# A change to a kernel

A Trainium2 kernel in raw Bass. Each change is traced through the code before it is run; then its result is given, and at the end why.

## The inputs

From the reference program:

~~~python
kernel_name = 'mk_flamingo_gated_d4_seqx_r8_d970b9'
~~~

The reference program's inputs, by name, type and shape:

~~~text
x: float32 [4, 256, 256]
ctx_512: float32 [4, 256, 64]
g_xattn: float32 [4]
g_ffn: float32 [4]
L0_xattn_Wq: float32 [64, 64]
L0_xattn_Wk: float32 [64, 64]
L0_xattn_gamma_raw: float32 []
L0_ffn_gate_w: float32 [16, 256]
L0_ffn_w13: float32 [16, 352, 256]
L0_ffn_w2: float32 [16, 256, 176]
L0_ffn_sw13: float32 [704, 256]
L0_ffn_sw2: float32 [256, 352]
L1_xattn_Wq: float32 [2048, 256]
L1_xattn_w_kc_q: float32 [16, 128, 192]
L1_xattn_w_kc_kv: float32 [16, 128, 64]
L1_xattn_W_qr: float32 [16, 192, 64]
L1_xattn_W_kr: float32 [16, 64, 64]
L1_xattn_Wo: float32 [256, 2048]
L1_ffn_w1: float32 [704, 256]
L1_ffn_w2: float32 [704, 256]
L1_ffn_w3: float32 [256, 704]
L2_xattn_Wc: float32 [256, 256]
L2_xattn_bc: float32 [256]
L2_ffn_W_base: float32 [256, 256]
L2_ffn_b_base: float32 [256]
L2_ffn_W_router: float32 [8, 256]
L2_ffn_A_w: float32 [8, 8, 256]
L2_ffn_B_w: float32 [8, 256, 8]
L3_xattn_Wq: float32 [256, 256]
L3_xattn_Wkv_expand: float32 [512, 64]
L3_xattn_Wout: float32 [256, 256]
L3_ffn_Wr: float32 [256, 8]
L3_ffn_br: float32 [8]
L3_ffn_Wd: float32 [8, 256, 16]
L3_ffn_bd: float32 [8, 16]
L3_ffn_Wu: float32 [8, 16, 256]
L3_ffn_bu: float32 [8, 256]
~~~

## The kernel

This version passes the check below. Parts that the changes do not touch are left out, as marked.

~~~python
from contextlib import ExitStack
import concourse.bass as bass
from concourse import mybir
F32 = mybir.dt.float32
BF16 = mybir.dt.bfloat16
ACT = mybir.ActivationFunctionType
ALU = mybir.AluOpType
AX = mybir.AxisListType.X
P = 128
NB = 4
S = 256
D = 256
TILES = NB * S // P
NH = 16
DC = 64
# ... lines 16 to 28 left out
ROUNDS = 2 * NB
PAIRS = NH // 2
ITEMS = ROUNDS * PAIRS
# ... lines 32 to 40 left out
def causal(n):
    return n >= NB
def job(n):
    return ("lora", n - 1) if n <= NB else ("adapter", n - 1 - NB)
def normalised():
    order = []
    for b in range(NB):
        order += [("graph", b), ("moe", b)]
    order += [("latent", b) for b in range(NB)] + [("ternary", b) for b in range(NB)] + [("late", 0)]
    for n in range(ROUNDS + 1):
        if n + 1 < ROUNDS:
            order.append(("late", n + 1))
        if n:
            order.append(("job", n))
    return order
NORMALISED = normalised()
def after_moe(b):
    return NORMALISED.index(("moe", b + 1) if b + 1 < NB else ("latent", 0))
# ... lines 59 to 62 left out
def latent_fills():
    order = [(6, "kr", 0, 0), (4, "q", 0, 0), (5, "q", 0, 1), (0, "s", 0, 0), (4, "q", 0, 2), (5, "q", 0, 3),
             (2, "s", 0, 1), (7, "turn", 0, 0), (6, "kr", 1, 0)]
    order += [(4 + i % 2, "q", 0, i) for i in range(4, PAIRS1)]
    for n in range(ITEMS1 + 2):
        if n < ITEMS1:
            order.append((4, "t", n // PAIRS1, n % PAIRS1))
        if 1 <= n <= ITEMS1:
            order.append((6, "o", (n - 1) // PAIRS1, (n - 1) % PAIRS1))
        if n + 2 < ITEMS1:
            order.append((2 * (n % 2), "s", (n + 2) // PAIRS1, (n + 2) % PAIRS1))
        if n % PAIRS1 == TURN1_AT and n // PAIRS1 + 1 < NB:
            order.append((6, "turn", n // PAIRS1 + 1, 0))
        if n + Q_AHEAD < ITEMS1:
            order.append((6, "q", (n + Q_AHEAD) // PAIRS1, n % PAIRS1))
        if n >= 2 and (n - 2) % PAIRS1 == 0:
            order.append((7, "y", (n - 2) // PAIRS1, 0))
    return order
def heads_of(p):
    c, jj, e = p // 4, p // 2 % 2, p % 2
    return c, e, (2 * jj, 2 * jj + 1)
def late_fills():
# ... lines 85 to 120 stand in the diff
    order = [("fold", 0, k) for k in range(3)] + [("graph", 0, 0), ("fold", 0, 3), ("turn", -1, 0)]
    for b in range(NB):
        order += [("router", b, 0), ("combine", b, 0)]
        if b + 1 < NB:
            order += [("fold", b + 1, k) for k in range(4)] + [("graph", b + 1, 0)]
        else:
            order.append(("abs", 0, 0))
        order.append(("turn", b, 0))
    return [("moe",) + key for key in order]
def all_fills():
    banks = {k: ["start"] for k in range(8)}
    banks[7] += moe_fills()
    for phase in PHASES:
        if phase in ("latent", "late"):
            for bank, what, b, k in latent_fills() if phase == "latent" else late_fills():
                banks[bank].append((phase, what, b, k))
# ... lines 137 to 141 left out
def fills_before(phase, bank):
    for n, key in enumerate(BANK_FILLS[bank]):
        if key[0] in PHASES[PHASES.index(phase):]:
# ... lines 145 to 148 left out
def fill_at(phase, what, b, k=0):
    for bank, keys in BANK_FILLS.items():
        if (phase, what, b, k) in keys:
            return bank, keys.index((phase, what, b, k)) + 1
    raise KeyError((phase, what, b, k))
def build(nc, a, out):
    with ExitStack() as ctx:
# ... lines 156 to 159 left out
        PS = ctx.enter_context(nc.psum_tensor("PS", [P, 8, 512], F32))
# ... lines 161 to 173 left out
        TG = sb("TG", [P, 9])
# ... lines 175 to 219 left out
        for slot in range(2):
            cut = areas(arena, slot * 4352)
            fold_w.append([cut(P, 4, D), cut(96, 2, 4, P), cut(DC, 4, 192), cut(DC, 4, DC),
# ... lines 223 to 226 left out
        PR, PT = cut(P, 2, 1024), cut(P, 2, 1024)
# ... lines 228 to 230 left out
        PL, PLT = cut(P, 2, 1024), cut(P, 2, 1024)
        OTR, XJ = cut(P, 2, S), cut(P, 2, S)
# ... lines 233 to 261 left out
        bc_2, biasb_2 = cut(P, D), cut(P, D)
# ... lines 263 to 288 left out
        filled = [sem(f"bank_filled{k}") for k in range(8)]
        drained = [sem(f"bank_drained{k}") for k in range(8)]
# ... lines 291 to 310 left out
        mv_ready, rstd_ready, xn_ready = sem("mv_ready"), sem("rstd_ready"), sem("xn_ready")
# ... lines 312 to 325 left out
        def next_no(phase, b):
            return NORMALISED.index((phase, 0)) + b + 1
        N_FIRST = 3
        @block.sync
        def _(sp):
# ... lines 331 to 368 left out
            for dst, name in ((half_rows, "half_rows"), (KG, "keys_2"), (VG, "values_2"), (wo_2, "wo_2"),
                              (bc_2, "bc_2"), (wb_2, "wb_2"), (ra_2, "ra_2"), (bt_2, "bt_2"),
                              (biasb_2, "biasb_2"), (wq_3, "wq_3"), (wk_3, "wk_3"), (wv_3, "wv_3"),
# ... lines 372 to 375 left out
            for b in range(NB):
                bank, value = fill_at("late", "job_y", NB + 1 + b)
# ... lines 378 to 382 left out
        def _(pool):
            def rstd(n, first=False):
                pool.wait_ge(mv_ready, n + 1)
                if not first:
                    pool.wait_ge(xn_ready, n)
# ... lines 388 to 431 left out
            for n in range(NORMALISED.index(("late", 1)), len(NORMALISED)):
                rstd(n)
        @block.scalar
        def _(act):
# ... lines 436 to 445 left out
            act.activation(TG[:, 0:8], gates[:, 0:8], ACT.Tanh)
            act.activation(TG[:, 8:9], gates[:, 8:9], ACT.Tanh, scale=0.5).then_inc(gates_ready, 1)
# ... lines 448 to 453 left out
            def evacuate(phase, what, b, k, *copies):
                bank, value = fill_at(phase, what, b, k)
                act.wait_ge(filled[bank], value)
                for dst, src in copies:
                    last = act.activation(dst, src, ACT.Copy)
                last.then_inc(drained[bank], 1)
            def fold_out(n, k):
# ... lines 461 to 464 left out
                evacuate("moe", "fold", n, k, (dst, src))
# ... lines 466 to 472 left out
            xt_out(fill_at("moe", "turn", -1)[1], 0)
            for b in range(NB):
# ... lines 475 to 480 left out
                for c in range(PAIRS0):
# ... lines 482 to 493 left out
                    if c == 1:
                        evacuate("moe", "combine", b, 0, (CT[p][:, :], PS[:, 7, 0:P].bitcast(BF16)))
# ... lines 496 to 500 left out
                    if c == TURN_AT:
                        xt_out(fill_at("moe", "turn", b)[1], 1 - p)
            def keys_out(j):
                bank, _ = fill_at("latent", "kr", j)
                evacuate("latent", "kr", j, 0, (KR[:, 2 * j * S:(2 * j + 2) * S], PS[:, bank, :]))
            def query_out(m):
                b, i = m // PAIRS1, m % PAIRS1
                bank, _ = fill_at("latent", "q", b, i)
                evacuate("latent", "q", b, i, (qT1[:, m % (2 * PAIRS1), :], PS[:, bank, 0:S]))
            def latent_turned(b):
                bank, value = fill_at("latent", "turn", b)
# ... lines 512 to 525 left out
            def turned_out(n):
# ... lines 527 to 529 left out
                evacuate("latent", "t", n // PAIRS1, n % PAIRS1,
                         (PT[:, n % 2, :].rearrange("p (e s) -> p e s", e=2), PS[:, 4:6, :]))
            def outputs_out(n):
                evacuate("latent", "o", n // PAIRS1, n % PAIRS1, (OT1[:, n % 2, :], PS[:, 6, 0:S]))
# ... lines 534 to 571 left out
            def late_queries(r):
                what = "q" if causal(r) else "turn"
                bank, value = fill_at("late", what, r)
                act.wait_ge(filled[bank], value)
                masked_out(r, PS[:, bank, :].rearrange("p (c s) -> p c s", c=2)).then_inc(drained[bank], 1)
            def late_values(r):
                bank, value = fill_at("late", "v", r)
                act.wait_ge(filled[bank], value)
                act.wait_ge(pads_set, 2)
                rows = PS[:, bank, :].rearrange("p (n e d) -> p n e d", e=2, d=16)
                slots = VC[r % 2].rearrange("p t f -> p (t f)").rearrange("p (n w) -> p n w", w=64)
                for e in range(2):
                    last = act.activation(slots[:, :, 48 * e:48 * e + 16], rows[:, :, e, :], ACT.Copy)
                last.then_inc(drained[bank], 1)
            def late_exponents(n):
# ... lines 587 to 593 stand in the diff
                    for i in range(2):
                        k, w = 2 * x + i, P if causal(r) and i == 0 else S
                        h = i * NH + 2 * p + x
                        last = act.activation(PL[:, n % 2, k * S:k * S + w], PS[:, bank + x, i * S:i * S + w],
                                              ACT.Exp, bias=NML[:, n % 2, k:k + 1],
                                              accum_out=DENL[:, r % 2, h:h + 1])
                last.then_inc(drained[bank], 1)
# ... lines 601 to 608 stand in the diff
                    last = act.activation(EX[:, i, 0:E3], LG[:, i, 0:E3], ACT.Exp, bias=NMAX[:, i:i + 1],
                                          accum_out=Z[:, i:i + 1])
                last.then_inc(exp_ready, 1)
            def job_mixed(r):
                if job(r)[0] == "lora":
                    evacuate("late", "job_mixed", r, 0, (HWT[:, :], PS[:, 7, 0:S]))
                else:
                    evacuate("late", "job_mixed", r, 0, (HWT[:, :], PS[:, 7, 0:S]),
                             (WT[0:E3, :], PS[0:E3, 7, S:2 * S]))
            def job_turned(r):
                evacuate("late", "job_turn", r, 0, (XJ, PS[:, 7, :].rearrange("p (c s) -> p c s", c=2)))
            act.wait_ge(drained[7], fills_before("late", 7))
            act.wait_ge(late_loaded, LATE)
            masked_out(0, XT[0][:, :, :]).then_inc(queries_ready, 1)
            late_exponents(0)
            late_exponents(1)
# ... lines 625 to 635 stand in the diff
                    else:
# ... lines 637 to 656 stand in the diff
        @block.vector
        def _(dve):
            done = [0, 0]
            parts = [0]
            def part():
# ... lines 662 to 664 left out
            def start(at_):
                done[0], done[1] = at_, 0
# ... lines 667 to 680 left out
            def stats(b):
                link(dve.bn_stats(BN[:, 0, :], X[:, b * 2, :]))
                link(dve.bn_stats(BN[:, 1, :], X[:, b * 2 + 1, :]))
                part()
                dve.bn_aggr(MV[:, 0, :], BN[:, 0, :])
                dve.bn_aggr(MV[:, 1, :], BN[:, 1, :]).then_inc(mv_ready, 1)
            def normalise(n, b, used, bank=7):
                dve.wait_ge(rstd_ready, n + 1)
                if used is not None:
                    dve.wait_ge(filled[bank], used)
                for i in range(2):
                    last = dve.tensor_scalar(XN[:, i, :], X[:, b * 2 + i, :], MV[:, i, 0:1], RS[:, i:i + 1],
                                             ALU.subtract, ALU.mult)
                last.then_inc(xn_ready, 1)
# ... lines 695 to 726 left out
            def graph_norm(b):
                n = NORMALISED.index(("graph", b))
                normalise(n, b, fill_at("moe", "turn", b - 2)[1] if b else None)
                dve.wait_ge(xn_ready, n + 1)
# ... lines 731 to 745 left out
            link(dve.tensor_scalar(CA[:, 2:3], TG[:, 8:9], -0.5, 0.5, ALU.mult, ALU.add))
            link(dve.tensor_tensor(CA[:, 0:1], CA[:, 2:3], TG[:, 0:1], ALU.mult))
            link(dve.tensor_scalar(CA[:, 3:4], TG[:, 8:9], 0.125, 0.125, ALU.mult, ALU.add))
            link(dve.tensor_tensor(CA[:, 1:2], CA[:, 3:4], TG[:, 0:1], ALU.mult))
            link(dve.tensor_scalar(CA[:, 2:3], TG[:, 5:6], 0.5, None, ALU.mult))
            dve.wait_ge(first_loaded, 16 * N_FIRST)
            stats(0)
# ... lines 753 to 756 left out
            stats(0)
            normalise(1, 0, None)
# ... lines 759 to 776 left out
            for b in range(NB):
# ... lines 778 to 806 left out
                for c in range(PAIRS0):
# ... lines 808 to 823 left out
                    if b + 1 < NB:
                        if c == 0:
                            stats(b + 1)
# ... lines 827 to 839 left out
                    if c == GRAPH_AT - 1:
                        stats((b + 1) % NB)
                    if c == GRAPH_AT:
                        normalise(after_moe(b), (b + 1) % NB,
                                  fill_at("moe", "turn", b - 1)[1])
                add_residual("moe", b, TG[:, 4:5])
# ... lines 846 to 864 left out
            def latent_scale(n):
# ... lines 866 to 868 left out
                rows = PR[:, n % 2, :].rearrange("p (k s) -> p k s", k=4)
                dve.tensor_tensor(rows, rows, DEN1[:, n % 2, :].unsqueeze(2).to_broadcast([P, 4, S]), ALU.mult) \
                    .then_inc(probs_scaled, 1)
            def latent_next(b):
                bank, used = fill_at("latent", "turn", b - 1) if b else fill_at("moe", "turn", NB - 1)
                normalise(next_no("latent", b), (b + 1) % NB, used, bank)
            sequence()
            latent_maximum(0)
            stats(1)
# ... lines 878 to 881 left out
            for n in range(ITEMS1 + 2):
                b, p = n // PAIRS1, n % PAIRS1
                if n + 2 < ITEMS1:
                    latent_maximum(n + 2)
                    if p == TURN1_AT - 2 and b + 1 < NB:
                        stats((b + 2) % NB)
# ... lines 888 to 890 left out
                if n >= PAIRS1 and p == 1:
                    output("latent", b - 1, TG[:, 1:2])
            sequence_end()
            def ternary(b, p, nb):
                dve.wait_ge(filled[6], fill("ternary", 6, b, -1))
                for k in range(CH1):
                    if k == 1:
                        stats(nb)
                    if k == 3:
                        normalise(next_no("ternary", b), nb, fill("ternary", 7, b, -1))
# ... lines 901 to 908 left out
            def add_bias(b, bias, gate):
                xb = X[:, 2 * b:2 * b + 2, :]
                link(dve.scalar_tensor_tensor(xb, bias.unsqueeze(1).to_broadcast([P, 2, D]), gate, xb,
                                              ALU.mult, ALU.add))
            def late_norm(r):
                n = NORMALISED.index(("late", r))
                if r == 1:
                    used = fills_before("late", 7)
# ... lines 917 to 925 stand in the diff
                if causal(r):
                    tops = NML[:, n % 2, :].rearrange("p (x i) -> p x i", i=2)
                    dve.tensor_reduce(tops[:, :, 0], PS[:, bank:bank + 2, 0:P], AX, ALU.max, negate=True)
                    dve.tensor_reduce(tops[:, :, 1], PS[:, bank:bank + 2, S:2 * S], AX, ALU.max,
                                      negate=True).then_inc(late_max, 1)
                else:
# ... lines 932 to 937 stand in the diff
                if r:
                    at_, turned = fill_at("late", "den_turn", r - 1)
                    dve.wait_ge(filled[at_], turned)
                dve.reciprocal(DENL[:, r % 2, :], DENL[:, r % 2, :]).then_inc(inverse_ready, 1)
            def divide(r):
                bank, value = fill_at("late", "den", r)
                dve.wait_ge(filled[bank], value)
                for c in range(2):
                    at_, turned = fill_at("late", "o", r, c)
                    dve.wait_ge(drained[at_], turned)
                dve.tensor_tensor(ON, OTR, PS[:, bank, :].rearrange("p (c s) -> p c s", c=2), ALU.mult) \
# ... lines 949 to 959 stand in the diff
                dve.wait_ge(filled[bank], value)
                n = E2 * R2 + E2 if kind == "lora" else E3 * R3 + E3
                found = PS[:, bank, 0:2 * n].rearrange("p (a n) -> p a n", a=2)
                if kind == "lora":
                    dve.tensor_copy(LR[:, :, 0:n], found).then_inc(drained[bank], 1)
                else:
                    dve.tensor_tensor(LR[:, :, 0:n], found, bdr_3.unsqueeze(1).to_broadcast([P, 2, n]), ALU.add) \
                        .then_inc(drained[bank], 1)
                dve.wait_ge(drained[bank], value)
                link(dve.tensor_scalar(LG[:, :, 0:8], LR[:, :, n - 8:n], 0.0 if kind == "lora" else BONUS, None,
                                       ALU.add))
                dve.tensor_reduce(NMAX[:, :], LG[:, :, 0:8], AX, ALU.max, negate=True).then_inc(nmax_ready, 1)
                dve.wait_ge(nmax_ready, NB + r)
            def job_choice(r):
                kind, _ = job(r)
                dve.wait_ge(exp_ready, r)
                if kind == "adapter":
# ... lines 977 to 984 left out
                for i in range(2):
                    last = dve.match_replace(REP[:, i, 0:14], T8[:, i, :], LG[:, i, :],
                                             -3.3e38 if kind == "lora" else 0.0)
                link(last)
                if kind == "lora":
# ... lines 990 to 993 left out
            def job_weights(r):
                kind, _ = job(r)
                link(dve.tensor_reduce(SU[:, :], SC[:, :, 0:8], AX, ALU.add))
                link(dve.reciprocal(SU[:, :], SU[:, :]))
                for i in range(2):
                    last = dve.tensor_scalar(CM[:, i, 0:8], SC[:, i, 0:8], SU[:, i:i + 1],
                                             2.0 if kind == "lora" else 1.0, ALU.mult, ALU.mult)
                link(last)
                for i in range(2):
                    if kind == "lora":
                        w = CM[:, i, 0:E2].unsqueeze(2).to_broadcast([P, E2, R2])
                        last = dve.tensor_tensor(HW[:, i, 0:E2 * R2].rearrange("p (e r) -> p e r", e=E2),
                                                 LR[:, i, 0:E2 * R2].rearrange("p (e r) -> p e r", e=E2), w,
                                                 ALU.mult)
                    else:
                        w = CM[:, i, 0:E3].unsqueeze(2).to_broadcast([P, E3, R3])
                        last = dve.scalar_tensor_tensor(HW[:, i, :].rearrange("p (e r) -> p e r", e=E3),
                                                        LR[:, i, 0:E3 * R3].rearrange("p (e r) -> p e r", e=E3),
                                                        0.0, w, ALU.max, ALU.mult)
                last.then_inc(weighted, 1)
            def job_output(r):
                kind, of = job(r)
                bank, value = fill_at("late", "job_y", r)
                dve.wait_ge(filled[bank], value)
                xb = X[:, 2 * of:2 * of + 2, :]
                dve.scalar_tensor_tensor(xb, PS[:, bank, :].rearrange("p (a d) -> p a d", a=2),
                                         TG[:, 6:7] if kind == "lora" else TG[:, 7:8], xb,
                                         ALU.mult, ALU.add).then_inc(drained[bank], 1)
                dve.wait_ge(drained[bank], value)
# ... lines 1023 to 1059 stand in the diff
            job_down(ROUNDS)
            job_choice(ROUNDS)
            job_weights(ROUNDS)
            job_output(ROUNDS)
            sequence_end()
        @block.tensor
        def _(pe):
# ... lines 1067 to 1083 left out
            def begin(phase, what, b, k=0):
                bank, value = fill_at(phase, what, b, k)
                pe.wait_ge(drained[bank], value - 1)
                return bank
            def fold(n, k):
# ... lines 1089 to 1091 left out
                begin("moe", "fold", n, k)
# ... lines 1093 to 1109 left out
            def graph_turn(b):
                pe.wait_ge(masked, b + 1)
                bank = begin("moe", "graph", b)
# ... lines 1113 to 1117 left out
            def turn(n, drain):
                pe.wait_ge(xn_ready, n + 1)
# ... lines 1120 to 1131 left out
            turn(1, fill_at("moe", "turn", -1)[1] - 1)
# ... lines 1133 to 1135 left out
            for b in range(NB):
                p = b % 2
                begin("moe", "router", b)
# ... lines 1139 to 1176 left out
                for c in range(PAIRS0):
# ... lines 1178 to 1180 left out
                    if c == 1:
                        pe.wait_ge(comb_ready, b + 1)
                        begin("moe", "combine", b)
# ... lines 1184 to 1197 left out
                    elif c == GRAPH_AT:
                        pe.wait_ge(abs_ready, 1)
                        bank = begin("moe", "abs", 0)
                        mm(PS[:, bank, 0:4], ones[:, :], absum[:, :], start=True, stop=True) \
                            .then_inc(filled[bank], 1)
                    if c == TURN_AT:
                        turn(after_moe(b), fill_at("moe", "turn", b)[1] - 1)
# ... lines 1205 to 1207 left out
            def latent_keys(j):
                if j == 0:
                    pe.wait_ge(kv_ready, 3 * NB)
                bank = begin("latent", "kr", j)
# ... lines 1212 to 1214 left out
            def latent_turn(b):
                pe.wait_ge(xn_ready, next_no("latent", b) + 1)
                bank = begin("latent", "turn", b)
# ... lines 1218 to 1222 left out
            def latent_query(m):
                b, i = m // PAIRS1, m % PAIRS1
                if i == 0:
                    at_, turned = fill_at("latent", "turn", b - 1) if b else fill_at("moe", "turn", NB - 1)
                    pe.wait_ge(drained[at_], turned)
                bank = begin("latent", "q", b, i)
# ... lines 1229 to 1232 left out
            def latent_scores(n):
                b, i = n // PAIRS1, n % PAIRS1
                if i == 0 and b % 2 == 0:
                    at_, keys = fill_at("latent", "kr", b // 2)
                    pe.wait_ge(drained[at_], keys)
                at_, query = fill_at("latent", "q", b, i)
                pe.wait_ge(drained[at_], query)
                bank = begin("latent", "s", b, i)
                for t in range(2):
                    for e in range(2):
                        rows = slice(e * DC, (e + 1) * DC)
                        last = mm(PS[:, bank + e, t * S:(t + 1) * S],
                                  qT1[rows, n % (2 * PAIRS1), t * P:(t + 1) * P], KR[rows, b * S:(b + 1) * S],
                                  start=True, stop=True)
                last.then_inc(filled[bank], 1)
            def latent_turned(n):
                pe.wait_ge(probs_scaled, n + 1)
                bank = begin("latent", "t", n // PAIRS1, n % PAIRS1)
                if n == 0:
                    at_, query = fill_at("latent", "q", 0, PAIRS1 - 1)
                    pe.wait_ge(drained[at_], query)
# ... lines 1254 to 1260 left out
            def latent_values(n):
                b = n // PAIRS1
                at_, turned = fill_at("latent", "t", b, n % PAIRS1)
                pe.wait_ge(drained[at_], turned)
                bank = begin("latent", "o", b, n % PAIRS1)
# ... lines 1266 to 1271 left out
            def latent_output(n):
                b, i = n // PAIRS1, n % PAIRS1
                at_, values = fill_at("latent", "o", b, i)
                pe.wait_ge(drained[at_], values)
                bank, _ = fill_at("latent", "y", b)
                if i == 0:
                    begin("latent", "y", b)
# ... lines 1279 to 1309 left out
            for bank, value in (fill_at("latent", "turn", NB - 2), fill_at("latent", "s", NB - 1, PAIRS1 - 2),
# ... lines 1311 to 1313 left out
            def ternary(b, p, nb):
# ... lines 1315 to 1335 left out
                turn(next_no("ternary", b), fill("ternary", 7, b, -1))
# ... lines 1337 to 1339 left out
            def late_scores(n):
                r, p = n // PAIRS, n % PAIRS
# ... lines 1342 to 1344 left out
                elif p == 0:
                    for what in ("q", "k") if causal(r) else ("turn",):
                        at_, value = fill_at("late", what, r)
                        pe.wait_ge(drained[at_], value)
                keys = KC[r % 2] if causal(r) else KG[:, :, r % NB * S:(r % NB + 1) * S]
                bank = begin("late", "s", r, p)
                for i in range(2):
                    w = P if causal(r) and i == 0 else S
                    for x, j in enumerate(tiles):
                        rows = slice(32 * j, 32 * j + 32)
                        last = mm(PS[:, bank + x, i * S:i * S + w], QM[r % 2][rows, e, c, i * P:(i + 1) * P],
                                  keys[rows, c, 0:w], start=i == 0 or not causal(r), stop=not causal(r),
                                  skip_group_check=True)
                if causal(r):
# ... lines 1359 to 1361 left out
                                      start=False, stop=True, skip_group_check=True)
                last.then_inc(filled[bank], 1)
            def late_turned(n):
                r, p = n // PAIRS, n % PAIRS
                at_, value = fill_at("late", "s", r, p)
# ... lines 1367 to 1384 stand in the diff
                if p % 4 == 0:
                    begin("late", "o", r, c)
                for t in range(2):
                    q0 = P if causal(r) and t == 1 else 0
                    for x, j in enumerate(tiles):
                        h = 8 * c + 2 * j + e
                        if causal(r):
                            v = VC[r % 2][:, t, 32 * h:32 * h + 32]
                        else:
                            at_ = h // 4 * 48 + 16 - 16 * e
                            v = VG[:, r % NB * 2 + t, at_:at_ + 32]
                        col = x * 512 + t * S
                        last = mm(PS[32 * j:32 * j + 32, 6, q0:S], v, PLT[:, n % 2, col:col + S - q0],
# ... lines 1398 to 1400 left out
            def late_turn(r):
                turn(NORMALISED.index(("late", r)), fill_at("late", "turn", r)[1] - 1)
            def late_query(r):
                at_, value = fill_at("late", "turn", r)
                pe.wait_ge(drained[at_], value)
                bank = begin("late", "q", r)
                for g in range(2):
                    for c in range(2):
                        last = mm(PS[:, bank, g * S:(g + 1) * S], wq_3[:, c, g * P:(g + 1) * P],
                                  XT[r % 2][:, c, :], start=c == 0, stop=c == 1)
                last.then_inc(filled[bank], 1)
            def late_keys(r):
                bank = begin("late", "k", r)
                context = ctxT[0:DC, r % NB * S:(r % NB + 1) * S]
                for g in range(2):
                    last = mm(PS[:, bank, g * S:(g + 1) * S], wk_3[:, g * P:(g + 1) * P], context,
                              start=True, stop=True)
                last.then_inc(filled[bank], 1)
            def late_context(r):
                bank = begin("late", "v", r)
# ... lines 1421 to 1424 left out
            def denominators_turn(r):
                pe.wait_ge(inverse_ready, r + 1)
                bank = begin("late", "den_turn", r)
# ... lines 1428 to 1431 left out
            def denominators(r):
                at_, value = fill_at("late", "den_turn", r)
                pe.wait_ge(drained[at_], value)
                bank = begin("late", "den", r)
                for c in range(2):
                    last = mm(PS[:, bank, c * S:(c + 1) * S], sel_den[:, c, :], RDT, start=True, stop=True)
                last.then_inc(filled[bank], 1)
            def late_output(r):
                at_, value = fill_at("late", "den", r)
                pe.wait_ge(drained[at_], value)
                bank = begin("late", "y", r)
                wo = wo_3 if causal(r) else wo_2
                for i in range(2):
                    for c in range(2):
                        last = mm(PS[:, bank, i * D:(i + 1) * D], ON[:, c, i * P:(i + 1) * P], wo[:, c, :],
                                  start=c == 0, stop=c == 1)
                last.then_inc(filled[bank], 1)
            def job_turn(r):
                turn(NORMALISED.index(("job", r)), fill_at("late", "job_turn", r)[1] - 1)
            def job_down(r):
                lora = job(r)[0] == "lora"
                at_, value = fill_at("late", "job_turn", r)
                pe.wait_ge(drained[at_], value)
                bank = begin("late", "job_down", r)
                n = E2 * R2 + E2 if lora else E3 * R3 + E3
                for i in range(2):
                    y = PS[:, bank, i * n:(i + 1) * n]
                    for c in range(2):
                        last = mm(y, XJ[:, c, i * P:(i + 1) * P], (ra_2 if lora else dr_3)[:, c, :],
                                  start=c == 0, stop=c == 1)
                last.then_inc(filled[bank], 1)
            def job_mixed(r):
                kind, _ = job(r)
                pe.wait_ge(weighted, r)
                bank = begin("late", "job_mixed", r)
                for i in range(2):
                    last = pe.transpose(PS[:, bank, i * P:(i + 1) * P], HW[:, i, :], ident[:, :])
                    if kind == "adapter":
                        last = pe.transpose(PS[0:E3, bank, S + i * P:S + (i + 1) * P], CM[:, i, 0:E3], ident[:, :])
                last.then_inc(filled[bank], 1)
            def job_y(r):
                lora = job(r)[0] == "lora"
                at_, value = fill_at("late", "job_mixed", r)
                pe.wait_ge(drained[at_], value)
                bank = begin("late", "job_y", r)
                for i in range(2):
                    y = PS[:, bank, i * D:(i + 1) * D]
                    tokens = slice(i * P, (i + 1) * P)
                    if lora:
                        mm(y, HWT[:, tokens], bt_2, start=True, stop=False)
                        for c in range(2):
                            last = mm(y, XJ[:, c, tokens], wb_2[:, c, :], start=False, stop=c == 1)
                    else:
                        mm(y, HWT[:, tokens], wu_3, start=True, stop=False)
                        last = mm(y, WT[:, tokens], bu_3, start=False, stop=True)
                last.then_inc(filled[bank], 1)
            late_scores(0)
            late_scores(1)
# ... lines 1490 to 1523 stand in the diff
            job_mixed(ROUNDS)
            job_y(ROUNDS)
def kernel(**inputs):
    import ml_dtypes
# ... lines 1528 to 1587 left out
    arrays["bc_2"] = np.broadcast_to(g["L2_xattn_bc"], (P, D))
# ... lines 1589 to 1593 left out
    arrays["biasb_2"] = np.broadcast_to(g["L2_ffn_b_base"], (P, D))
# ... lines 1595 to 1601 left out
    den = np.zeros((NH, 2, P), f32)
    for p in range(PAIRS):
        c, e, tiles = heads_of(p)
        for x, j in enumerate(tiles):
            den[2 * p + x, c, 32 * j + 16 * e:32 * j + 16 * e + 16] = 1.0
    arrays["sel_den"] = den
# ... lines 1608 to 1611 left out
    aps = {k[3:]: nc.dram_tensor(k, v.shape, mybir.dt.from_np(v.dtype), kind="ExternalInput").ap()
           for k, v in arrays.items()}
    out = nc.dram_tensor("out", (NB * S, D), F32, kind="ExternalOutput").ap()
# ... lines 1615 to 1617 left out
~~~

## The check

Each version is built for the chip and then run in the instruction-level simulator with its race detector on. The run must end, and the outputs must be finite and agree with the reference within bounds. A version can fail by a data race, a semaphore race, a deadlock, NaN or inf, wrong values, a read of memory that it has not written, or a refusal by the build. The simulator fills memory that was never written with NaN and refuses most reads of bytes that still belong to an earlier tile. The race detector takes semaphore waits and drains, with what follows from them, as order. Queue order serves between TensorE's matmuls and transposes, except in the row-tile case below; on another engine it does not order a compute instruction's write after an earlier compute instruction's read, whatever the distance. It also counts as data races, when nothing orders them, two engines on one PSUM bank and 32-partition quadrant, reads included; two matmuls from different row tiles of one tiling mode into one bank and quadrant; and two Pool instructions in which different Q7 cores both read or both write the same 16 partitions, the cores being counted from each operand's start partition. A wait on an engine's compute instruction covers its earlier compute instructions. Most reads of SBUF or PSUM bytes last written under another tensor's name are refused, padding included.

## Change 1, to the kernel above

~~~diff
--- before.py
+++ after.py
@@ -85,36 +85,36 @@
     order = [(0, "s", 0, 0), (2, "s", 0, 1)]
     for n in range(ITEMS + 1):
         r, p = n // PAIRS, n % PAIRS
-        if n < ITEMS:
-            order.append((4, "t", r, p))
-        if n and (n - 1) % 4 == 3:
-            order.append((6, "o", (n - 1) // PAIRS, (n - 1) % PAIRS // 4))
         ahead = r + 1 < ROUNDS
+        if n + 2 < ITEMS:
+            order.append((2 * (n % 2), "s", (n + 2) // PAIRS, (n + 2) % PAIRS))
+        if p == 0 and r:
+            order.append((7, "den", r - 1, 0))
         if p == 1 and ahead:
             order.append((7, "turn", r + 1, 0))
         if p == 2 and ahead and causal(r + 1):
             order.append((7, "q", r + 1, 0))
         if p == 3 and ahead and causal(r + 1):
+            order.append((7, "k", r + 1, 0))
+        if p == 5 and r:
+            order.append((7, "job_turn", r, 0))
+        if p == 6 and r:
+            order.append((7, "job_down", r, 0))
+        if n < ITEMS:
+            order += [(4, "t", r, p), (5, "tb", r, p)]
+        if n and (n - 1) % 4 == 3:
+            order.append((6, "o", (n - 1) // PAIRS, (n - 1) % PAIRS // 4))
+        if p == 1 and r > 1:
+            order.append((7, "job_mixed", r - 1, 0))
+        if p == 2 and r:
+            order.append((7, "y", r - 1, 0))
+        if p == 3 and r > 1:
+            order.append((7, "job_y", r - 1, 0))
+        if p == 4 and ahead and causal(r + 1):
             order.append((7, "v", r + 1, 0))
-        if p == 7 and r:
-            order.append((7, "job_y", r, 0))
-        if n + 2 < ITEMS:
-            order.append((2 * (n % 2), "s", (n + 2) // PAIRS, (n + 2) % PAIRS))
-        if p == 0 and r:
-            order.append((7, "den", r - 1, 0))
-        if p == 1 and r:
-            order.append((7, "y", r - 1, 0))
-        if p == 2 and ahead and causal(r + 1):
-            order.append((7, "k", r + 1, 0))
-        if p == 3 and r:
-            order.append((7, "job_turn", r, 0))
-        if p == 4 and r:
-            order.append((7, "job_down", r, 0))
-        if p == 6 and r:
-            order.append((7, "job_mixed", r, 0))
         if p == 7:
             order.append((7, "den_turn", r, 0))
-    order.append((7, "y", ROUNDS - 1, 0))
+    order += [(7, "job_mixed", ROUNDS - 1, 0), (7, "job_y", ROUNDS - 1, 0), (7, "y", ROUNDS - 1, 0)]
     order += [(7, "job_" + step, ROUNDS, 0) for step in ("turn", "down", "mixed", "y")]
     return order
 def moe_fills():
@@ -587,7 +587,7 @@
                 r, p = n // PAIRS, n % PAIRS
                 act.wait_ge(late_max, n + 1)
                 if n >= 2:
-                    bank, value = fill_at("late", "t", (n - 2) // PAIRS, (n - 2) % PAIRS)
+                    bank, value = fill_at("late", "tb", (n - 2) // PAIRS, (n - 2) % PAIRS)
                     act.wait_ge(filled[bank], value)
                 bank = 2 * (n % 2)
                 for x in range(2):
@@ -601,8 +601,7 @@
             def late_turned(n):
                 r = n // PAIRS
                 w = 384 if causal(r) else 512
-                rows = PLT[:, n % 2, :].rearrange("p (x s) -> p x s", x=2)
-                evacuate("late", "t", r, n % PAIRS, (rows[:, :, 0:w], PS[:, 4:6, 0:w]))
+                evacuate("late", "t", r, n % PAIRS, (PLT[:, n % 2, 0:w], PS[:, 4, 0:w]))
             def job_exp(r):
                 act.wait_ge(nmax_ready, NB + r)
                 for i in range(2):
@@ -625,11 +624,6 @@
             for n in range(ITEMS + 1):
                 r, p = n // PAIRS, n % PAIRS
                 ahead = r + 1 < ROUNDS
-                if n < ITEMS:
-                    late_turned(n)
-                if n and (n - 1) % 4 == 3:
-                    c = (n - 1) % PAIRS // 4
-                    evacuate("late", "o", (n - 1) // PAIRS, c, (OTR[:, c, :], PS[:, 6, 0:S]))
                 if p == 1 and ahead:
                     if causal(r + 1):
                         xt_out(fill_at("late", "turn", r + 1)[1], (r + 1) % 2)
@@ -637,20 +631,27 @@
                         late_queries(r + 1)
                 if p == 2 and ahead and causal(r + 1):
                     late_queries(r + 1)
+                if p == 3 and ahead and causal(r + 1):
                     evacuate("late", "k", r + 1, 0,
                              (KC[(r + 1) % 2], PS[:, 7, :].rearrange("p (c s) -> p c s", c=2)))
-                if p == 3 and ahead and causal(r + 1):
-                    late_values(r + 1)
+                if p == 5 and r:
+                    job_turned(r)
+                if p == 7 and r:
+                    job_exp(r)
+                if n < ITEMS:
+                    late_turned(n)
+                if n and (n - 1) % 4 == 3:
+                    c = (n - 1) % PAIRS // 4
+                    evacuate("late", "o", (n - 1) // PAIRS, c, (OTR[:, c, :], PS[:, 6, 0:S]))
                 if n + 2 < ITEMS:
                     late_exponents(n + 2)
-                if p == 3 and r:
-                    job_turned(r)
-                if p == 5 and r:
-                    job_exp(r)
-                if p == 6 and r:
-                    job_mixed(r)
+                if p == 1 and r > 1:
+                    job_mixed(r - 1)
+                if p == 4 and ahead and causal(r + 1):
+                    late_values(r + 1)
                 if p == 7:
                     evacuate("late", "den_turn", r, 0, (RDT, PS[0:NH, 7, 0:S]))
+            job_mixed(ROUNDS - 1)
             job_turned(ROUNDS)
             job_exp(ROUNDS)
             job_mixed(ROUNDS)
@@ -917,9 +918,9 @@
                 else:
                     used = fill_at("late", "job_turn" if r > 2 else "turn", r - 2 if r > 2 else 1)[1]
                 normalise(n, r % NB, used)
-                if not causal(r):
-                    dve.wait_ge(xn_ready, n + 1)
-                    add_bias(r, bc_2, TG[:, 2:3])
+            def late_bias(r):
+                dve.wait_ge(xn_ready, NORMALISED.index(("late", r)) + 1)
+                add_bias(r, bc_2, TG[:, 2:3])
             def late_maximum(n):
                 r, bank = n // PAIRS, 2 * (n % 2)
                 dve.wait_ge(filled[bank], fill_at("late", "s", r, n % PAIRS)[1])
@@ -932,6 +933,12 @@
                     dve.tensor_reduce(NML[:, n % 2, :],
                                       PS[:, bank:bank + 2, :].rearrange("p x (i s) -> p (x i) s", i=2), AX,
                                       ALU.max, negate=True).then_inc(late_max, 1)
+            def late_turned(n):
+                r = n // PAIRS
+                w = 384 if causal(r) else 512
+                bank, value = fill_at("late", "tb", r, n % PAIRS)
+                dve.wait_ge(filled[bank], value)
+                dve.tensor_copy(PLT[:, n % 2, 512:512 + w], PS[:, bank, 0:w]).then_inc(drained[bank], 1)
             def inverses(r):
                 bank, value = fill_at("late", "s", r, PAIRS - 1)
                 dve.wait_ge(drained[bank], value)
@@ -949,11 +956,11 @@
                     .then_inc(drained[bank], 1)
             def job_norm(r):
                 n = NORMALISED.index(("job", r))
-                kind, of = job(r)
-                normalise(n, of, fill_at("late", "turn", min(r + 1, ROUNDS - 1))[1])
-                if kind == "lora":
-                    dve.wait_ge(xn_ready, n + 1)
-                    add_bias(of, biasb_2, TG[:, 6:7])
+                what, at_ = ("turn", r + 1) if r + 1 < ROUNDS else ("job_turn", r - 1)
+                normalise(n, job(r)[1], fill_at("late", what, at_)[1])
+            def job_bias(r):
+                dve.wait_ge(xn_ready, NORMALISED.index(("job", r)) + 1)
+                add_bias(job(r)[1], biasb_2, TG[:, 6:7])
             def job_down(r):
                 kind, _ = job(r)
                 bank, value = fill_at("late", "job_down", r)
@@ -1023,37 +1030,47 @@
             def mixed(r):
                 output("late", r, TG[:, 3:4] if causal(r) else TG[:, 2:3])
             sequence()
+            late_maximum(0)
+            stats(1)
+            late_maximum(1)
+            late_norm(1)
             add_bias(0, bc_2, TG[:, 2:3])
-            stats(1)
-            late_norm(1)
-            late_maximum(0)
-            late_maximum(1)
+            late_bias(1)
             for n in range(ITEMS):
                 r, p = n // PAIRS, n % PAIRS
-                if p == 2 and r:
+                if n + 2 < ITEMS:
+                    late_maximum(n + 2)
+                late_turned(n)
+                if p == 0:
+                    if 0 < r and not causal(r + 1):
+                        late_bias(r + 1)
+                    if r > 1:
+                        job_weights(r - 1)
+                if p == 1 and r:
+                    divide(r - 1)
+                if p == 3 and r:
                     mixed(r - 1)
                     stats(job(r)[1])
-                if p == 5 and r:
-                    job_down(r)
-                if p == 6 and r:
-                    job_choice(r)
-                    job_weights(r)
-                if n + 2 < ITEMS:
-                    late_maximum(n + 2)
-                if p == 0 and r:
-                    divide(r - 1)
-                if p == 2 and r:
+                if p == 4 and r:
+                    if r > 1:
+                        job_output(r - 1)
                     job_norm(r)
+                if p == 5:
+                    if r and job(r)[0] == "lora":
+                        job_bias(r)
+                    if r + 2 < ROUNDS:
+                        stats((r + 2) % NB)
                 if p == 6:
+                    if r:
+                        job_down(r)
                     inverses(r)
                     if r + 2 < ROUNDS:
-                        stats((r + 2) % NB)
-                if p == 7:
-                    if r:
-                        job_output(r)
-                    if r + 2 < ROUNDS:
                         late_norm(r + 2)
+                if p == 7 and r:
+                    job_choice(r)
+            job_weights(ROUNDS - 1)
             divide(ROUNDS - 1)
+            job_output(ROUNDS - 1)
             mixed(ROUNDS - 1)
             stats(NB - 1)
             job_norm(ROUNDS)
@@ -1367,18 +1384,22 @@
                 pe.wait_ge(drained[at_], value)
                 bank = begin("late", "t", r, p)
                 for x in range(2):
+                    if x == 1:
+                        last.then_inc(filled[bank], 1)
+                        begin("late", "tb", r, p)
                     for t in range(2):
                         first = 1 if causal(r) and t == 1 else 0
                         for i in range(first, 2):
                             col = (2 * x + i) * S + t * P
                             last = pe.transpose(PS[:, bank + x, t * S + (i - first) * P:t * S + (i - first + 1) * P],
                                                 PL[:, n % 2, col:col + P], ident[:, :])
-                last.then_inc(filled[bank], 1)
+                last.then_inc(filled[bank + 1], 1)
             def late_values(n):
                 r, p = n // PAIRS, n % PAIRS
                 c, e, tiles = heads_of(p)
-                at_, value = fill_at("late", "t", r, p)
-                pe.wait_ge(drained[at_], value)
+                for half_ in ("t", "tb"):
+                    at_, value = fill_at("late", half_, r, p)
+                    pe.wait_ge(drained[at_], value)
                 if p == 0 and causal(r):
                     at_, value = fill_at("late", "v", r)
                     pe.wait_ge(drained[at_], value)
@@ -1490,34 +1511,36 @@
             for n in range(ITEMS + 1):
                 r, p = n // PAIRS, n % PAIRS
                 ahead = r + 1 < ROUNDS
-                if n < ITEMS:
-                    late_turned(n)
-                if n:
-                    late_values(n - 1)
+                if n + 2 < ITEMS:
+                    late_scores(n + 2)
+                if p == 0 and r:
+                    denominators(r - 1)
                 if p == 1 and ahead:
                     late_turn(r + 1)
                 if p == 2 and ahead and causal(r + 1):
                     late_query(r + 1)
                 if p == 3 and ahead and causal(r + 1):
+                    late_keys(r + 1)
+                if p == 5 and r:
+                    job_turn(r)
+                if p == 6 and r:
+                    job_down(r)
+                if n < ITEMS:
+                    late_turned(n)
+                if n:
+                    late_values(n - 1)
+                if p == 1 and r > 1:
+                    job_mixed(r - 1)
+                if p == 2 and r:
+                    late_output(r - 1)
+                if p == 3 and r > 1:
+                    job_y(r - 1)
+                if p == 4 and ahead and causal(r + 1):
                     late_context(r + 1)
-                if p == 7 and r:
-                    job_y(r)
-                if n + 2 < ITEMS:
-                    late_scores(n + 2)
-                if p == 0 and r:
-                    denominators(r - 1)
-                if p == 1 and r:
-                    late_output(r - 1)
-                if p == 2 and ahead and causal(r + 1):
-                    late_keys(r + 1)
-                if p == 3 and r:
-                    job_turn(r)
-                if p == 4 and r:
-                    job_down(r)
-                if p == 6 and r:
-                    job_mixed(r)
                 if p == 7:
                     denominators_turn(r)
+            job_mixed(ROUNDS - 1)
+            job_y(ROUNDS - 1)
             late_output(ROUNDS - 1)
             job_turn(ROUNDS)
             job_down(ROUNDS)
~~~

### Trace

1. The diff, hunk by hunk.
- `late_fills`: new order of fills on bank 7. The "s" fills move to the head of each trip, and a new fill "tb" appears on bank 5.
- ACT `late_exponents`: waits for "tb" of item n-2 instead of "t".
- ACT `late_turned`: copies only bank 4 into `PLT[:, n % 2, 0:w]`.
- ACT loop: reordered. `job_mixed` is one round later, "k" moves to p == 3's front part, `late_values` to p == 4.
- DVE `late_norm`/`late_bias`: the bias add is split off.
- DVE `late_turned`: new, copies bank 5 to `PLT[:, n % 2, 512:512 + w]` and increments `drained[5]`.
- DVE `job_norm`/`job_bias`: split, with a new `used` wait.
- DVE loop: reordered. `divide` goes from p == 0 to p == 1, `mixed` from 2 to 3, and `late_turned(n)` comes second in each trip.
- PE `late_turned`: increments `filled[4]` after the first half and `filled[5]` after the second. `late_values` waits for both drains.
- PE loop: reordered like the fills.

2. Does the fill list match the order in which PE fills bank 7? In the list, round r gives: p0 den(r-1); p1 turn(r+1), job_mixed(r-1); p2 q(r+1), y(r-1); p3 k(r+1), job_y(r-1); p4 v(r+1); p5 job_turn(r); p6 job_down(r); p7 den_turn(r). The PE loop calls the same functions at the same p, and on the same side of `late_turned(n)`. The tail is job_mixed(7), job_y(7), y(7), then the four job steps of round 8, and PE's tail agrees. At n = 64, r is 8 and `denominators(7)` is present in both. The counts agree.

3. The split of "t". With x == 1, `last.then_inc(filled[bank], 1)` attaches to the last transpose of the first half, then `begin("late", "tb", r, p)` waits on `drained[5]`. Bank 5 is PSUM; DVE reads it as the one input, and the output is SBUF, which is legal. The widths agree: the causal half has 2 + 1 blocks of 128 = 384, otherwise 512. `PLT` is free when written, because PE issued `late_values(n-2)` ahead of `late_turned(n)`; the Trainium skill states that matmuls complete in program order, so `filled[5]` covers those reads. `PL` is protected by ACT's "tb" wait.

4. XN and MV. `late_norm(3)` follows job 1 in `NORMALISED` and waits for job_turn 1. `job_norm(7)` follows job 6, since there is no late 8, and the new expression gives ("job_turn", 6). After adapter `job_norm(5)` at n = 44, `stats(3)` at n = 45 rewrites `MV`. DVE has then passed `late_turned(45)`, whose "tb" PE fills after `job_turn(5)`, which waited for `xn_ready`. The read of `MV` is therefore ordered first.

5. The bias adds. `late_bias(2)` and `late_bias(3)` come at n = 8 and 16, after `late_norm(2)` and `late_norm(3)` (n = 6, 14), and before the lora stats of those batches. `late_bias(1)` is issued before the loop. Values are kept.

6. Now the waits across engines, by hand, for bank 7. Round 0, n = 1: PE issues `late_turn(1)`; its predecessor on bank 7 is from an earlier phase, so no DVE step inside this loop is needed. DVE's `late_turned(1)` gets its tb. At n = 2 to 7, r = 0, so den, y and the job steps do not appear; den_turn(0) is drained by ACT at n = 7. Round 0 runs through.

7. n = 8, r = 1, p = 0. PE: `late_scores(10)`, then `denominators(0)`, which fills bank 7 with den(0), then `late_turned(8)`, which fills t(8) and tb(8). DVE: `late_maximum(10)`, `late_turned(8)`, then at p == 0 `late_bias(2)`; `job_weights` needs r > 1. No `divide` at this trip: it now reads `if p == 1 and r: divide(r - 1)`. So den(0) is still undrained when both engines reach n = 9.

8. n = 9, r = 1, p = 1. PE: `late_scores(11)`, then `late_turn(2)`, that is `turn(..., fill_at("late", "turn", r)[1] - 1)`. The fill before turn(2) on bank 7 is den(0), so the drain count passed is den(0)'s own value. DVE: `late_maximum(11)` passes on PE's scores, then `late_turned(9)`, which does `dve.wait_ge(filled[bank], value)` for tb(9), and only afterwards `divide(0)`.

9. Who can release whom? den(0) is drained only by `divide`, in its `.then_inc(drained[bank], 1)`. `divide(0)` stands behind DVE's wait for tb(9). tb(9) is filled by PE's `late_turned(9)`, which the new loop places after `late_turn(2)`. `late_turn(2)` waits for den(0)'s drain. That is a closed cycle: PE waits for DVE and DVE for PE. The body of `turn` is left out, but its second parameter is named `drain` and every caller passes the predecessor's count; without that wait PE would overwrite den(0) before `divide` reads it.

10. Could ACT break it? ACT at n = 9 does `xt_out` for turn(2), which needs turn(2) filled, so ACT waits too. ACT never increments den's drain. In the old loop `divide(r - 1)` ran at p == 0, with no DVE wait for a later transpose ahead of it.

11. The other places. k at p == 3 repeats the pattern: for r = 3, PE's `late_keys(4)` needs y(2) drained by `mixed(2)`, which DVE issues after `late_turned(27)`, whose tb PE fills after `late_keys(4)`. By contrast `late_context` at p == 4 comes after PE's `late_turned`, so `job_output(r - 1)` can run; job_down at p == 6 and den_turn at p == 7 are likewise in a workable order.

12. Weighing. No race or illegal operand was found in the trips before n = 9. The cycle at n = 9 holds on every schedule, since both queues issue their waits in program order, and the second cycle at n = 27 is never reached. The forecast is a deadlock, met in round 1 between `late_turn(2)` on PE and `late_turned(9)` on DVE.

Verdict before the run: it deadlocks (chance of passing: 4 in 100).

### Result

The version deadlocked.

~~~text
DeadlockException: Deadlock detected!
simulate(): machine quiescent with 17 timeline(s) still parked — deadlock:
  Core 0: PE waits for ACT, ACT waits for PE.
  The program has branches, so an instruction said to be still to come may never run.
  Core 0: PE is stuck at I-6571 (Matmult, kernel.py:1140): bank_drained7 (Sem115) is 46 and must be >= 47. ACT I-1201 (Activation, kernel.py:570) would add 1, but comes 1 instruction after I-1200, where ACT is stuck; 72 more instructions would add to it.
  Core 0: ACT is stuck at I-1200 (Activation, ke
~~~

## Trying a fix

Steps 8 to 10 found it: `late_turn(2)` needs `bank_drained7` at 47, den(0)'s drain, while `divide(0)` waits behind DVE's `late_turned(9)`. ACT I-1201, likely in `masked_out`, drains turn(2) itself; the message is cut afterwards. Both `divide` and step 11's `mixed` need an earlier trip.

~~~diff
--- before.py
+++ after.py
@@ -1047,7 +1047,7 @@
                     if r > 1:
                         job_weights(r - 1)
-                if p == 1 and r:
+                if p == 0 and r:
                     divide(r - 1)
-                if p == 3 and r:
+                if p == 2 and r:
                     mixed(r - 1)
                     stats(job(r)[1])
~~~

At p == 0, `divide` needs only den and the "o" drains, all reachable without DVE's next trip. At p == 2, `mixed` needs y, which PE fills after that trip's transposes, so `late_keys(4)` finds it drained. Bank 7 keeps its fill order. The earlier `stats` still follows a "tb" filled after `late_turn(r + 1)`, so `MV` stays ordered. The remaining risk is a race in the split banks or in left-out lines that the deadlock hid. A pass is likely. Chance of passing: 77 in 100.

The patched version passed the check.

The run bears out that the late places of the drains, behind DVE's "tb" waits, were the fault, in the simulator only, as the patched version was not run on a chip. The patch cures it: `divide(r - 1)` goes to p == 0 and `mixed(r - 1)`, with its `stats`, to p == 2. It gives up the later places that the change chose for them. No run tested the `mixed` hunk alone. The try guessed at the left-out `masked_out` for I-1201, and marked this as likely. Its sentence on `MV` does not fit r = 7, where there is no `late_turn(8)`; there the moved `stats` follows a "tb" that PE fills after `job_turn(6)`.

## Why change 1 failed

The rule is in the code: `begin` makes a fill of bank 7 wait for its predecessor's drain, so nothing that the drain depends on may come after that fill on PE. That `turn` waits in the same way is likely, as its body is left out.

In the earlier passing kernel `divide` ran at p == 0 and `mixed` at p == 2, and DVE had no wait ahead of them for a transpose that PE issues after the fill they drain. By the code's own waits a chip would hang too (not run).

The trace in hindsight. Step 10 names the wrong call: `causal(2)` is false, so at n = 9 ACT runs `late_queries(2)`, not `xt_out`; it waits for the same fill, so the conclusion stands. Steps 7 to 9 decided the case and hold. Step 9 rested on the left-out body of `turn`; the message shows a PE Matmult held on `bank_drained7`, which supports it. The printed part of the message does not show DVE, so that half of the cycle stands on the printed loop. Step 11's second cycle was not reached in the failing run, and it also rests on the left-out `output`. The patched version does not have it, since `mixed(r - 1)` there runs one trip earlier.

To carry over. When an engine takes over an evacuation and loops are reordered, check for each PSUM bank fill that the instruction draining its predecessor does not sit behind a wait for something PE issues only after that fill.
